# A change to a kernel

A Trainium2 kernel in Tile. Each change is traced through the code before it is run; then its result is given, and at the end why.

## The inputs

From the reference program:

~~~python
kernel_name = 'mk_decoder_preln_d1_seqx_r2_2b562a'
~~~

The reference program's inputs, by name, type and shape:

~~~text
x: float32 [2, 2048, 512]
ctx_1024: float32 [2, 128, 512]
mask_SxS2_bk0: bool [2048, 128]
L0_attn_w_fc: float32 [512, 512]
L0_attn_w_proj: float32 [512, 512]
L0_attn_ln_g: float32 [512]
L0_attn_ln_b: float32 [512]
L0_xattn_Wq: float32 [512, 1024]
L0_xattn_Wk: float32 [512, 1024]
L0_xattn_Wv: float32 [512, 1024]
L0_xattn_Wo: float32 [1024, 512]
L0_ffn_gate_w: float32 [512, 32]
L0_ffn_shared_gate_w: float32 [512, 1024]
L0_ffn_shared_up_w: float32 [512, 1024]
L0_ffn_shared_down_w: float32 [1024, 512]
L0_ffn_routed_gate_w: float32 [32, 512, 1024]
L0_ffn_routed_up_w: float32 [32, 512, 1024]
L0_ffn_routed_down_w: float32 [32, 1024, 512]
~~~

## The kernel

This version passes the check below. Parts that the changes do not touch are left out, as marked.

~~~python
import concourse.bass as bass
import concourse.tile as tile
from concourse import mybir
from contextlib import ExitStack, contextmanager
from itertools import chain, cycle
from concourse.bass import ds
F32 = mybir.dt.float32
FR = mybir.dt.float32r
BF = mybir.dt.bfloat16
I32 = mybir.dt.int32
U32 = mybir.dt.uint32
U8 = mybir.dt.uint8
A = mybir.AluOpType
AF = mybir.ActivationFunctionType
AX = mybir.AxisListType
EN = mybir.EngineType
PSUM = bass.MemoryType.PSUM
DRAM = bass.MemoryType.DRAM
T = 4096
C = 512
E = 32
FI = 1024
EPS = 1e-5
FLT_MAX = 3.4028234663852886e38
CAP = [448, 384] + [256] * 5 + [192] * 4 + [128] * 13 + [64] * 8
BLOCKS = [-(-c // 128) for c in CAP]
BASE = [sum(BLOCKS[:r]) for r in range(E)]
NB = sum(BLOCKS)
NOV = 64
NBLK = NB + NOV
PAIRS = 3
def f32(ap):
    return ap.bitcast(F32)
class Ctx:
    SLOTS = {"A": 8, "B": 8, "C": 6, "D": 6, "E": 4, "F": 8, "G": 4, "H": 3, "I": 2, "J": 2, "K": 2}
    def __init__(self, tc, stack):
        self.tc, self.nc = tc, tc.nc
        enter = stack.enter_context
        self.c = enter(tc.tile_pool(name="c", bufs=1))
        self.sm = enter(tc.tile_pool(name="sm", bufs=3))
        self.raw = enter(tc.tile_pool(name="raw", bufs=6))
        self.W = enter(tc.tile_pool(name="W", bufs=45))
        self.a = enter(tc.tile_pool(name="a", bufs=1))
        self.ps = enter(tc.tile_pool(name="ps", bufs=2, space=PSUM))
    def tile(self, tag, name, dt=F32, shape=(128, 512)):
        return self.a.tile(list(shape), dt, name=name, tag=tag, bufs=self.SLOTS[tag])
    def piece(self, name, shape=(128, 512)):
        return self.W.tile(list(shape), FR, name=name, tag="W")
    def bank(self, tag, name, shape=(128, 512)):
        return self.ps.tile(list(shape), F32, name=name, tag=tag)
    def small(self, name, n=1, dt=F32, bufs=3):
        return self.sm.tile([128, n], dt, name=name, tag=name, bufs=bufs)
    def after(self, *instructions):
        stack = ExitStack()
        for i in instructions:
            stack.enter_context(self.tc.issue_after(i.ins))
        return stack
@contextmanager
def later(g, n):
    g.tc.cur_priority += n
    yield
    g.tc.cur_priority -= n
def split(g, hi, lo, src, lo_engine=None, hi_engine=None):
    if isinstance(lo_engine, cycle):
        lo_engine = next(lo_engine)
    if hi_engine is None:
        g.nc.scalar.copy(hi, src)
    else:
        hi_engine.tensor_copy(hi, src)
    (lo_engine or g.nc.vector).tensor_tensor(lo, src, f32(hi), A.subtract)
def split_steps(g, dram, hi, lo, lo_engine=None):
    for k in range(len(hi)):
        at = 0
        for h, l in zip(hi[k], lo[k]):
            n = h.shape[-1]
            raw = g.raw.tile([128, n], F32, name="raw", tag="raw")
            g.nc.sync.dma_start(raw[:], dram[k * 128:(k + 1) * 128, at:at + n])
            split(g, h, l, raw[:], lo_engine)
            at += n
        if at > 256 or k % 2:
            yield
def weight_steps(g, dram, nk, width, name, lo_engine=None):
    hi, lo = ([[g.piece(name + z)[:] for _ in range(width // 512)] for _ in range(nk)] for z in "hl")
    yield from split_steps(g, dram, hi, lo, lo_engine)
    return hi, lo
def part(w, k, c):
    return w[k][c // 4][:, c % 4 * 128:c % 4 * 128 + 128]
def run(steps):
    try:
        while True:
            next(steps)
    except StopIteration as end:
        return end.value
def rstd(g, var, n, name):
    nc = g.nc
    ve, r0, t, r = (g.small(name + z, n) for z in ("v", "p", "t", "r"))
    nc.vector.tensor_scalar(ve[:], var, EPS, None, A.add)
    g.pow = nc.gpsimd.tensor_tensor(r0[:], ve[:], g.mhalf[:, 0:n], A.pow)
    nc.vector.scalar_tensor_tensor(t[:], r0[:], -0.5, ve[:], A.mult, A.mult)
    nc.vector.tensor_tensor(t[:], t[:], r0[:], A.mult)
    nc.vector.scalar_tensor_tensor(r[:], t[:], 1.5, r0[:], A.add, A.mult)
    return r
def ln_stats(g, xs, name):
    nc = g.nc
    n = len(xs)
    mv = g.sm.tile([128, n, 2], F32, name=name + "m", tag=name + "m")
    for i, x in enumerate(xs):
        s6 = g.small(name + "s", 6)
        nc.vector.bn_stats(s6[:], x)
        nc.vector.bn_aggr(mv[:, i, :], s6[:])
        yield
    return mv, rstd(g, mv[:, :, 1], n, name)
def normalise(g, out, x, mv, rs, i):
    return g.nc.vector.tensor_scalar(out, x, mv[:, i, 0:1], rs[:, i:i + 1], A.subtract, A.mult)
def three(terms):
    (wh, wl), (xh, xl) = terms
    return (wl, xh), (wh, xl), (wh, xh)
def context_steps(g, ctxT, wk, wv, wq, wo, kst, vst):
    nc = g.nc
    pool = nc.gpsimd
    wk2 = yield from weight_steps(g, wk, 4, 1024, "wk", pool)
    ctx = [[g.piece("ctx", (128, 2, 256)) for _ in range(2)] for _ in range(2)]
    c2 = [[c[k // 2][:, k % 2, :] for k in range(4)] for c in ctx]
    yield from split_steps(g, ctxT, *([[c] for c in cs] for cs in c2), pool)
    ks = [g.piece("ks", (128, 2, 256))[:] for _ in range(2)]
    vs = [g.piece("vs", (128, 2, 128))[:] for _ in range(2)]
    for k in ks:
        nc.gpsimd.memset(f32(k), 0.0)
    yield
    for p in range(8):
        o = g.bank("P4", "ck", (128, 256))
        n = 0
        for k in range(4):
            for w, c in three((wk2, c2)):
                nc.tensor.matmul(o[:], part(w, k, p), c[k], start=n == 0, stop=n == 11)
                n += 1
        for b in range(2):
            s = ks[b]
            for h in range(2):
                r = slice(64 * h, 64 * h + 64)
                col = slice(128 * h, 128 * h + 128)
                split(g, s[r, 0, col], s[r, 1, col], o[r, b * 128:(b + 1) * 128])
            nc.sync.dma_start(kst[b, :, p, :, :], f32(s))
        yield
    for c in range(2):
        v = yield from weight_steps(g, wv[:, c * 512:(c + 1) * 512], 4, 512, "wv", pool)
        for b in range(2):
            o = g.bank("P4", "cv")
            n = 0
            for k in range(4):
                for w, x in three((v, c2)):
                    nc.tensor.matmul(o[:], x[k][:, b * 128:(b + 1) * 128], w[k][0], start=n == 0, stop=n == 11)
                    n += 1
            for i in range(4):
                s = vs[i % 2]
                for h in range(2):
                    halves = [s[:, h, 0:64], s[:, h, 64:128]]
                    split(g, halves[h], halves[1 - h], o[:, i * 128 + 64 * h:i * 128 + 64 * h + 64])
                nc.sync.dma_start(vst[b, :, 4 * c + i, :, :], f32(s))
            yield
    g.wq2 = yield from weight_steps(g, wq, 4, 1024, "wq", pool)
    g.wo2 = yield from weight_steps(g, wo, 8, 512, "wo", pool)
def stage0(g, x, wfcT, wpT, lnT, x1, background):
    nc = g.nc
    NT = T // 512
    LAG = 7
    gb = g.c.tile([128, 2, 4], F32, name="gb")
    with later(g, 20):
        nc.sync.dma_start(gb[:], lnT)
    ys, qs = {}, {}
    def prep(t):
        rows = [slice(t * 512 + s * 128, t * 512 + s * 128 + 128) for s in range(4)]
        xt = [g.tile("G", "xt") for _ in rows]
        for v, r in zip(xt, rows):
            nc.sync.dma_start(v[:], x[r, :])
        yield
        mv = g.sm.tile([128, 4, 2], F32, name="am", tag="am")
        for i, v in enumerate(xt):
            s6 = g.small("as", 6)
            nc.vector.bn_stats(s6[:], v[:])
            nc.vector.bn_aggr(mv[:, i, :], s6[:])
            yield
        ve, r0, tt, rs, of = (g.small("a" + z, 8) for z in "vptro")
        nc.vector.tensor_scalar(ve[:, 0:4], mv[:, :, 1], EPS, None, A.add)
        nc.vector.tensor_scalar(ve[:, 4:8], mv[:, :, 1], 1.0 + EPS, EPS * EPS, A.mult, A.add)
        power = nc.gpsimd.tensor_tensor(r0[:], ve[:], g.mhalf[:], A.pow)
        nc.vector.scalar_tensor_tensor(tt[:], r0[:], -0.5, ve[:], A.mult, A.mult)
        nc.vector.tensor_tensor(tt[:], tt[:], r0[:], A.mult)
        nc.vector.scalar_tensor_tensor(rs[:], tt[:], 1.5, r0[:], A.add, A.mult)
        mean = mv[:, :, 0].unsqueeze(1).to_broadcast([128, 2, 4])
        nc.vector.scalar_tensor_tensor(of[:].rearrange("p (a n) -> p a n", a=2), mean, -1.0,
                                       rs[:].rearrange("p (a n) -> p a n", a=2), A.mult, A.mult)
        if t > 0:
            yield
        ys[t] = []
        for i, v in enumerate(xt):
            y = g.tile("C", "y")
            if t == 0 and i % 2:
                g.first = nc.vector.tensor_scalar(y[:], v[:], mv[:, i, 0:1], rs[:, 4 + i:5 + i], A.subtract, A.mult)
            else:
                nc.scalar.activation(y[:], v[:], AF.Identity, bias=of[:, 4 + i:5 + i], scale=rs[:, 4 + i:5 + i])
            ys[t].append(y)
            if i % 2:
                yield
        sc = g.small("bv", 4)
        nc.vector.tensor_scalar(sc[:], rs[:, 0:4], 1.0, None, A.add)
        for i, v in enumerate(xt):
            with g.after(power):
                nc.gpsimd.tensor_scalar(v[:], v[:], sc[:, i:i + 1], of[:, i:i + 1], A.mult, A.add)
            nc.sync.dma_start(x1[rows[i], :], v[:])
            if i % 2:
                yield
    def prep_head(t, h):
        pt = g.bank("P4", "pt")
        for s in range(4):
            nc.tensor.transpose(pt[:, s * 128:(s + 1) * 128], ys[t][s][:, h * 128:(h + 1) * 128], g.ident)
        g.q = nc.scalar.activation(pt[:], pt[:], AF.Identity, bias=gb[:, 1, h:h + 1], scale=gb[:, 0, h:h + 1])
        qh, ql = g.tile("E", "qh", FR), g.tile("F", "ql", FR)
        split(g, qh[:], ql[:], pt[:])
        qs[t, h] = (qh, ql)
    run(prep(0))
    steps = weight_steps(g, wfcT, 4, 512, "kw", cycle((nc.vector, nc.gpsimd)))
    with g.after(g.first):
        kw = run(steps)
    prep_head(0, 0)
    prep_head(0, 1)
    with g.after(g.q):
        vw = run(weight_steps(g, wpT, 4, 512, "vw"))
    prep_head(0, 2)
    prep_head(0, 3)
    P, oT, cur = {}, {}, {}
    def av(t, h, kt):
        p = P.pop((t, h, kt))
        if kt == 0:
            cur["o"] = g.bank("P3", "o")
        o = cur["o"]
        j, rb = divmod(kt, 4)
        for n, (w, y) in enumerate(three(([part(v, rb, j) for v in vw], p))):
            nc.tensor.matmul(o[:], w, y[:], start=kt == 0 and n == 0, stop=kt == 15 and n == 2)
        if kt < 15:
            return
        oT[h] = g.tile("D", "oT")
        nc.scalar.copy(oT[h][:], o[:])
        if h < 3:
            return
        for s in range(4):
            rows = x1[t * 512 + s * 128:t * 512 + s * 128 + 128, :]
            b = g.tile("IJ"[s % 2] if t < NT - 1 else "G", "b")
            nc.sync.dma_start(b[:], rows)
            pt = g.bank("P4", "pt")
            for hh in range(4):
                nc.tensor.transpose(pt[:, hh * 128:(hh + 1) * 128], oT[hh][:, s * 128:(s + 1) * 128], g.ident)
            nc.vector.tensor_tensor(b[:], pt[:], b[:], A.add)
            nc.sync.dma_start(rows, b[:])
    steps = [(t, h, kt) for t in range(NT) for h in range(4) for kt in range(16)]
    marks = []
    for i, (t, h, kt) in enumerate(steps):
        if h == 0 and kt == 2 and t + 1 < NT:
            todo = prep(t + 1)
            next(todo)
        if t + 1 < NT and (h > 0 or kt > 6) and kt % 2:
            with g.after(*marks):
                next(todo, None)
        if t > 0 and h > 0 and kt % 8 == 6:
            with g.after(*marks):
                next(background, None)
        if h > 0 and t + 1 < NT and kt == 12:
            prep_head(t + 1, h - 1)
        if h == 0 and t > 0 and kt == 8:
            prep_head(t, 3)
        s = g.bank(("P1", "P2")[kt % 2], "s")
        j, rb = divmod(kt, 4)
        for n, (w, y) in enumerate(three(([part(k, j, rb) for k in kw], qs[t, h]))):
            nc.tensor.matmul(s[:], w, y[:], start=n == 0, stop=n == 2)
        if i >= LAG:
            av(*steps[i - LAG])
        r = g.tile("K", "rl")
        m0 = nc.scalar.activation(r[:], s[:], AF.Relu)
        apart = i % 8 in (1, 3, 5, 6, 7)
        p = g.tile("H", "p") if apart else s
        m1 = nc.vector.tensor_tensor(p[:], s[:], r[:], A.mult)
        marks = [m0, m1]
        if (t, h, kt) == (NT - 1, 2, 0):
            g.marks = marks
        ph, pl = g.tile("A", "ph", FR), g.tile("B", "pl", FR)
        split(g, ph[:], pl[:], p[:], nc.gpsimd if apart else None, nc.vector if i % 8 == 2 else None)
        P[t, h, kt] = (ph, pl)
    run(background)
    for st in steps[len(steps) - LAG:]:
        av(*st)
def place(t):
    at = t // 4 * 4 + t % 2 * 2 + t % 4 // 2
    return slice(at * 256, at * 256 + 256)
def stage1(g, x1, mask, kst, vst, gate, x2, zT, zF, xs, ef, background):
    nc = g.nc
    NT = T // 256
    yT, Q, PP, PT, V, Z = {}, {}, {}, {}, {}, {}
    def transposed(rows, name, tags="BBEF", banks=("P4", "P4")):
        hi, lo = [], []
        for c in range(2):
            pt = g.bank(banks[c], "tr", (128, 2, 256))
            for k in range(2):
                for s in range(2):
                    nc.tensor.transpose(pt[:, k, s * 128:(s + 1) * 128], rows[s][:, (2 * c + k) * 128:(2 * c + k + 1) * 128], g.ident)
            hi.append(g.tile(tags[c], name + "h", FR, (128, 2, 256)))
            lo.append(g.tile(tags[2 + c], name + "l", FR, (128, 2, 256)))
            split(g, hi[c][:], lo[c][:], pt[:])
        return hi, lo
    def prep(t):
        xt = []
        for s in range(2):
            v = g.raw.tile([128, 512], F32, name="xt", tag="raw")
            nc.sync.dma_start(v[:], x1[t * 256 + s * 128:t * 256 + s * 128 + 128, :])
            xt.append(v)
        mk = g.a.tile([128, 2, 128], U8, name="mk", tag="mk", bufs=2)
        tm = t % 8
        nc.sync.dma_start(mk[:].rearrange("p a n -> p (a n)").bitcast(I32), mask[:, tm * 64:tm * 64 + 64])
        yield
        mv, rs = run(ln_stats(g, [v[:] for v in xt], "a"))
        for i, v in enumerate(xt):
            normalise(g, v[:], v[:], mv, rs, i)
        m = g.a.tile([128, 2, 128], F32, name="m", tag="m", bufs=2)
        nc.vector.tensor_scalar(m[:], mk[:], 1.0, FLT_MAX, A.subtract, A.mult)
        yield
        yT[t] = (*transposed(xt, "y", banks=("P4", "P4") if t else ("P1", "P2")), m)
    with g.after(*g.marks):
        run(prep(0))
    wq2, wo2 = g.wq2, g.wo2
    kt = [g.piece("kt", (128, 2, 256)) for _ in range(8)]
    vt = [g.piece("vt", (128, 2, 2, 128)) for _ in range(4)]
    gw = g.tile("C", "gw", FR, (128, 4, 2 * E))
    graw = g.raw.tile([128, 4, E], F32, name="graw", tag="raw")
    nc.sync.dma_start(graw[:], gate)
    split(g, gw[:, :, 0:E], gw[:, :, E:2 * E], graw[:])
    def load_k(b, q4):
        for p in (2 * q4, 2 * q4 + 1):
            nc.sync.dma_start(f32(kt[p][:]), kst[b, :, p, :, :])
    def load_v(b, q4):
        nc.sync.dma_start(f32(vt[q4][:]), vst[b, :, 2 * q4:2 * q4 + 2, :, :])
    for q4 in range(4):
        load_k(0, q4)
        load_v(0, q4)
    def queries(t, q4):
        hi, lo, m = yT[t]
        o = g.bank("P2", "q", (128, 2, 256))
        for i in range(2):
            p = 2 * q4 + i
            n = 0
            for k in range(4):
                for w, y in three((wq2, (hi, lo))):
                    nc.tensor.matmul(o[:, i, :], part(w, k, p), y[k // 2][:, k % 2, :], start=n == 0, stop=n == 11)
                    n += 1
        qh, ql = g.tile("J", "qh", FR, (128, 2, 256)), g.tile("K", "ql", FR, (128, 2, 256))
        split(g, qh[:], ql[:], o[:])
        Q[t, q4] = (qh, ql)
    def scores(t, q4):
        q2 = Q.pop((t, q4))
        m = yT[t][2]
        out = []
        for s in range(2):
            o = g.bank("P3", "sc")
            for i in range(2):
                p = 2 * q4 + i
                for n, (kk, q) in enumerate(three(((kt[p][:, 0, :], kt[p][:, 1, :]), q2))):
                    nc.tensor.matmul(o[:, i * 256:(i + 1) * 256], q[:, i, s * 128:(s + 1) * 128], kk, start=n == 0, stop=n == 2)
            e = g.tile("A", "e")
            mx, nm, su, ri = (g.small(z, 4, bufs=6) for z in ("mx", "nm", "su", "ri"))
            for h in range(4):
                hs = slice(h * 128, (h + 1) * 128)
                nc.vector.tensor_tensor_reduce(out=e[:, hs], in0=o[:, hs], in1=m[:, s, :], scale=1.0, scalar=-FLT_MAX,
                                               op0=A.add, op1=A.max, accum_out=mx[:, h:h + 1])
            with later(g, 40):
                nc.vector.tensor_scalar(nm[:], mx[:], -0.125, None, A.mult)
                for h in range(4):
                    hs = slice(h * 128, (h + 1) * 128)
                    nc.scalar.activation(e[:, hs], e[:, hs], AF.Exp, bias=nm[:, h:h + 1], scale=0.125, accum_out=su[:, h:h + 1])
                nc.vector.reciprocal(ri[:], su[:])
                e4 = e[:].rearrange("p (h n) -> p h n", h=4)
                nc.gpsimd.tensor_tensor(e4, e4, ri[:].unsqueeze(2).to_broadcast([128, 4, 128]), A.mult)
            out.append(e)
        PP[t, q4] = out
    def turn(t, q4):
        e = PP.pop((t, q4))
        PT[t, q4] = []
        for i in range(2):
            pt = g.bank("P4", "pt", (128, 2, 256))
            for h in range(2):
                for s in range(2):
                    hs = slice((2 * i + h) * 128, (2 * i + h + 1) * 128)
                    nc.tensor.transpose(pt[:, h, s * 128:(s + 1) * 128], e[s][:, hs], g.ident)
            p2 = g.tile("HB"[i], "ph", FR, (128, 2, 256)), g.tile("IA"[i], "pl", FR, (128, 2, 256))
            split(g, p2[0][:], p2[1][:], pt[:])
            PT[t, q4].append(p2)
    def values(t, q4, h):
        p2 = PT[t, q4]
        if h == 0:
            V[t, q4] = g.raw.tile([128, 2, 256], F32, name="v", tag="raw")
        v = V[t, q4]
        av = g.bank("P2", "av", (128, 2, 256))
        for i in range(2):
            for n, x_ in enumerate(p2[i][::-1]):
                nc.tensor.matmul(av[:, i, :], vt[q4][:, i, h, :], x_[:, h, :], start=n == 0, stop=n == 1)
        at, other = slice(64 * h, 64 * h + 64), slice(64 - 64 * h, 128 - 64 * h)
        nc.scalar.copy(v[at], av[other])
        nc.vector.tensor_tensor(v[at], av[at], v[at], A.add)
        if h == 0:
            return
        del PT[t, q4]
        vh, vl = g.tile("C", "vh", FR, (128, 2, 256)), g.tile("D", "vl", FR, (128, 2, 256))
        split(g, vh[:], vl[:], v[:], nc.gpsimd)
        V[t, q4] = (vh, vl)
    def outputs(t, q4):
        if q4 == 0:
            Z[t] = [g.bank("P1", "wo") for _ in range(2)]
        v2 = V.pop((t, q4))
        for s in range(2):
            for i in range(2):
                p = 2 * q4 + i
                for n, (w, y) in enumerate(three((wo2, v2))):
                    nc.tensor.matmul(Z[t][s][:], y[:, i, s * 128:(s + 1) * 128], w[p][0], start=p == 0 and n == 0, stop=p == 7 and n == 2)
    def finish(t):
        z = []
        rows = [slice(t * 256 + s * 128, t * 256 + s * 128 + 128) for s in range(2)]
        for s in range(2):
            v = g.tile("G", "xr")
            nc.sync.dma_start(v[:], x1[rows[s], :])
            z.append(v)
        yield
        for s, o in enumerate(Z.pop(t)):
            nc.vector.tensor_tensor(z[s][:], o[:], z[s][:], A.add)
            nc.sync.dma_start(x2[rows[s], :], z[s][:])
        yield
        mv, rs = run(ln_stats(g, [v[:] for v in z], "b"))
        for i, v in enumerate(z):
            if t >= NT - 2:
                z[i] = g.W.tile([128, 512], F32, name="zn", tag="W")
            normalise(g, z[i][:], v[:], mv, rs, i)
        yield
        z2 = transposed(z, "z", "BBEF" if t < NT - 2 else "JJKK")
        for i in range(2):
            for c in range(2):
                nc.sync.dma_start(zT[i, :, 2 * c:2 * c + 2, place(t)], f32(z2[i][c][:]))
        with later(g, 40):
            for c in range(2 if t > 3 else 0):
                v = g.tile("D", "zf", F32, (128, 2, 256))
                nc.gpsimd.tensor_tensor(v[:], f32(z2[0][c][:]), f32(z2[1][c][:]), A.add)
                nc.sync.dma_start(zF[:, 2 * c:2 * c + 2, place(t)], v[:])
        yield
# ... lines 449 to 454 left out
        ls = g.a.tile([2 * E, 256], F32, name="ls", tag="ls", bufs=1)
# ... lines 456 to 460 left out
        l = g.sm.tile([128, 2, E], F32, name="l", tag="l", bufs=2)
        nc.vector.tensor_copy(l[:], lg[:, :, E:2 * E])
        nc.vector.tensor_tensor(l[:], lg[:, :, 0:E], l[:], A.add)
        m8 = g.sm.tile([128, 2, 8], F32, name="m8", tag="m8")
        i8 = g.sm.tile([128, 2, 8], U32, name="i8", tag="i8")
# ... lines 466 to 473 left out
        for s in range(2):
            nc.scalar.activation(z[s][:], z[s][:], AF.Copy, scale=sg[:, s:s + 1])
            nc.sync.dma_start(xs[rows[s], :], z[s][:])
    steps = [(t, q4) for t in range(NT) for q4 in range(4)]
    pre, post = {}, {}
    def at(i):
        return steps[i] if 0 <= i < len(steps) else None
    def go(d, k, make):
        if 0 <= k < NT:
            if k not in d:
                d[k] = make(k)
            next(d[k], None)
    for _ in range(2):
        go(pre, 1, prep)
    queries(0, 0)
    for i in range(4 * NT + 12):
# ... lines 490 to 505 left out
        if i % 4 != 1:
            go(pre, (i + 2) // 4 + 1, prep)
        for after in (7, 8, 8, 9, 10, 11):
            if i >= after and (i - after) % 4 == 0:
                go(post, (i - after) // 4, finish)
        for _ in range({4 * NT - 2: 5, 4 * NT + 2: 3}.get(i, 0)):
            next(background)
    run(background)
def bc(ap, axis, n):
    k = ap.shape[-1]
    return ap.unsqueeze(axis).to_broadcast([128, n, k] if axis == 1 else [128, k, n])
def route(g, ef, tab, tri, lists, ids, plan, idx):
    nc = g.nc
    V = nc.vector
    room = []
    def small(name, dt=F32, n=E):
        if not room or room[-1][1] + n > 512:
            room.append([g.raw.tile([128, 512], F32, name="small", tag="raw"), 0])
        v, at = room[-1]
        room[-1][1] += n
        return v[:, at:at + n].bitcast(dt)
    def big(name, tag="K"):
        return g.tile(tag, "R_" + name, BF, (128, E, E))
    def table(name, a, b, op, c=None, op2=None, tag="K"):
        w = big(name, tag)
        V.tensor_tensor(w[:], a, b, op)
        if c is not None:
            V.tensor_tensor(w[:], w[:], c, op2)
        return w
    def total(out, w):
        V.tensor_reduce(out, w, AX.X, A.add)
    consts = g.a.tile([128, 256], F32, name="consts", tag="m", bufs=2)
# ... lines 538 to 540 left out
    tri32 = g.tile("K", "tri32", F32, (128, 256))
    nc.sync.dma_start(tri32[:], tri)
    trib = g.tile("K", "trib", BF, (128, 256))
    V.tensor_copy(trib[:], tri32[:])
    yield
    oh = table("oh", bc(io, 1, E), bc(ef[:], 2, E), A.is_equal, tag="J")
    run, n = oh, 1
    while n < E:
        to = big("run", "JK"[n in (1, 4, 16)])
        nc.scalar.copy(to[:, 0:n, :], run[:, 0:n, :])
        V.tensor_tensor(to[:, n:E, :], run[:, n:E, :], run[:, 0:E - n, :], A.add)
        run, n = to, 2 * n
        yield
    pos = [g.tile("G", "pos", F32, (128, 16, E)) for _ in range(2)]
    for hf in range(2):
        o = g.bank("P4", "rt", (128, 16, E))
        first = 1 - hf
        for w, x, t in ((0, oh, 0), (128, run, -1)):
            k = first if w else 0
            nc.tensor.matmul(o[:, k:, :].rearrange("p t e -> p (t e)"), trib[:, w:w + 128],
# ... lines 561 to 564 left out
    o = g.bank("P4", "rt", (128, E))
    nc.tensor.matmul(o[:], trib[:, 128:256], run[:, E - 1, :], start=True, stop=True)
    tot, key, rank = small("tot"), small("key"), small("rank")
    V.tensor_copy(tot[:], o[:])
# ... lines 569 to 603 left out
    for hf in range(2):
# ... lines 605 to 607 left out
        sel = g.tile("K", "sel", F32, (128, 16, E))
        past = g.tile("K", "past", F32, (128, 16, E))
# ... lines 610 to 637 left out
    for t in range(E):
        nc.gpsimd.indirect_dma_start(out=flat[t % 4], out_offset=bass.IndirectOffsetOnAxis(ap=dst[:, t:t + 1], axis=0),
                                     in_=toki[:, t:t + 1], in_offset=None)
        if t % 2:
            yield
    parts = []
    for v in lists:
        parts.append(g.W.tile([128, NBLK], I32, name="list", tag="W"))
# ... lines 646 to 651 left out
def shared_weights(g, wg, wu, wd):
    g.sw = {}
    for name, w in (("g", wg), ("u", wu)):
        g.sw[name] = o = [[], []]
        for k in range(4):
            if k % 2 == 0:
                pair = [g.piece("sw", (128, 2, 256)) for _ in range(2)]
            for z in range(2):
                o[z].append([g.piece("sw")[:], pair[z][:, k % 2, :]])
            yield from split_steps(g, w[k * 128:k * 128 + 128, 0:768], o[0][k:], o[1][k:])
    g.sw["d"] = yield from weight_steps(g, wd[0:768, :], 6, 512, "sd")
PRODUCTS = {1: (0, "A11", "B11"), 2: (0, "A12", "B21"), 3: (2, "S4", "B22"), 4: (1, "A22", "T4"),
            5: (2, "S1", "T1"), 6: (1, "S2", "T2"), 7: (1, "S3", "T3")}
TURN = (1, 6, 5, 7, 2, 4, 3)
INPUTS = {"A11": "EEEE", "S2": "FFFF", "S1": "FFFF", "S3": "AAAA", "A12": "AAAA", "A22": "BBBB", "S4": "BBBB"}
def sums(g, zF, G, out, engine):
# ... lines 668 to 670 left out
    for j in range(2):
        a = {}
        for half in range(2):
            for c in range(2):
                a[half, c] = v = g.W.tile([128, 512], F32, name="zs", tag="W")
# ... lines 676 to 687 left out
class Pairs:
    def __init__(self, g, sgu, wS):
        self.g, self.sgu, self.wS, self.engine = g, sgu, wS, g.nc.vector
    def raw(self, p, k):
        v = self.g.raw.tile([128, 512], F32, name="raw", tag="raw")
        self.g.nc.sync.dma_start(v[:], self.sgu[p, k])
        return v
    def put(self, v, p=None, n=None):
        g = self.g
        hi, lo = g.piece("swh"), g.piece("swl")
        split(g, hi[:], lo[:], v[:], self.engine)
        if n is not None:
            for i, x in enumerate((hi, lo)):
                g.nc.sync.dma_start(self.wS[p, n - 1, i], f32(x[:]))
        return hi, lo
    def minus(self, out, x, y):
        self.engine.tensor_tensor(out[:], x[:], y[:], A.subtract)
    def sums(self, p):
        b12, b22 = self.raw(p, 1), self.raw(p, 3)
        t3 = self.g.raw.tile([128, 512], F32, name="raw", tag="raw")
# ... lines 708 to 720 left out
        yield
    def steps(self, p, w):
        for n in TURN:
            b = PRODUCTS[n][2]
            if b[0] == "B":
                w[b] = self.put(self.raw(p, "11 12 21 22".split().index(b[1:])))
            else:
                w[b] = self.g.piece("swh"), self.g.piece("swl")
                for i in range(2):
                    self.g.nc.sync.dma_start(f32(w[b][i][:]), self.wS[p, int(b[1]) - 1, i])
            yield
def down_weights(g, wd, p, w):
    for c in range(2):
        raw = g.raw.tile([128, 512], F32, name="raw", tag="raw")
        g.nc.sync.dma_start(raw[:], wd[(2 * p + c) * 128:(2 * p + c + 1) * 128, :])
        w[c] = g.piece("dwh"), g.piece("dwl")
        split(g, w[c][0][:], w[c][1][:], raw[:], g.nc.gpsimd)
        yield
def z_tiles(g, name):
    tags = iter(INPUTS[name])
    return [[g.tile(next(tags), "z", FR) for _ in range(2)] for _ in range(2)]
def load_z(g, zT, SUM, G, name, engine):
    z = z_tiles(g, name)
    for j in range(2):
        if name[0] == "S":
            split(g, z[j][0][:], z[j][1][:], SUM[name][j][:], engine)
            continue
        at = G * 1024 + (int(name[1]) - 1) * 512
        for i in range(2):
            g.nc.sync.dma_start(f32(z[j][i][:]), zT[i, :, (int(name[2]) - 1) * 2 + j, at:at + 512])
    return z
def shared(g, zT, zF, x2, out, pairs, wd, routing, rest, rest_weights):
    nc = g.nc
    NG = T // 1024
    Z, H, ACC, SUM = {}, {}, {}, {}
    def plain_up(t, c, z):
# ... lines 757 to 765 left out
        s = g.tile("H", "s")
        nc.scalar.activation(s[:], o[0][:], AF.Silu)
        nc.vector.tensor_tensor(o[1][:], o[1][:], s[:], A.mult)
        hh, hl = g.tile("C", "hh", FR), g.tile("D", "hl", FR)
        split(g, hh[:], hl[:], o[1][:])
        H[t, c] = (hh, hl)
    def plain_down(t, s):
        o = g.bank("P1" if t == 0 and s > 1 else "P4", "d")
        for c in range(2 * PAIRS):
            for n, (w, y) in enumerate(three((g.sw["d"], H[t, c]))):
                nc.tensor.matmul(o[:], y[:, s * 128:(s + 1) * 128], w[c][0], start=c == 0 and n == 0, stop=c == 2 * PAIRS - 1 and n == 2)
        b = g.tile("I", "b")
        nc.sync.dma_start(b[:], x2[rows(0, t, s), :])
        nc.vector.tensor_tensor(b[:], o[:], b[:], A.add)
        nc.sync.dma_start(out[rows(0, t, s), :], b[:])
    def rows(G, half, s):
        at = (4 * G + s // 2 * 2 + half) * 256 + s % 2 * 128
        return slice(at, at + 128)
    def up(G, p, w, between):
# ... lines 785 to 788 left out
        def gate_or_up(x, v, s, half, c):
            if x == 0:
                nc.scalar.activation(s[:], v, AF.Silu)
                return
            engine = nc.gpsimd if (half, c) == (1, 1) else nc.vector
            engine.tensor_tensor(v, v, s[:], A.mult)
            hh, hl = g.tile("C", "hh", FR), g.tile("D", "hl", FR)
            split(g, hh[:], hl[:], v, engine)
            H[G, p, half, c] = hh, hl
        for n in TURN:
            at, a, b = PRODUCTS[n]
            for x in range(2):
# ... lines 801 to 806 left out
                if n == 1:
                    P1[x] = g.tile("G", "p1")
                    nc.scalar.copy(P1[x][:], o[:])
                elif n == 6:
                    U2[x] = g.tile("H", "u2")
                    nc.vector.tensor_tensor(U2[x][:], o[:], P1[x][:], A.add)
                elif n == 7:
                    U3[x] = g.tile("I", "u3")
# ... lines 815 to 820 left out
                elif n == 2:
                    if x == 0:
                        new.append(g.tile("H", "s"))
# ... lines 824 to 831 left out
    def down(G, p, w, half, s):
# ... lines 833 to 837 left out
        if p == 0:
            ACC[half, s] = g.W.tile([128, 512], F32, name="acc", tag="W")
# ... lines 840 to 845 left out
    parts = sums(g, zF, 1, SUM, nc.vector)
    ahead = chain(pairs.sums(0), pairs.sums(1), pairs.steps(0, w))
    for t in range(2):
        z = [[g.tile(("EF", "AB")[t][i], f"z{i}", FR) for _ in range(4)] for i in range(2)]
# ... lines 850 to 852 left out
        for c in range(2 * PAIRS):
# ... lines 854 to 857 left out
            if t == 1 or c > 1:
                next(ahead, None)
                if t == 1 and c < 3:
                    next(ahead, None)
            if t == 1:
                next(parts, None)
    for n in TURN:
        a = PRODUCTS[n][1]
        Z[a] = load_z(g, zT, SUM, 1, a, nc.vector)
        next(ahead, None)
    run(ahead)
    pairs.engine = nc.gpsimd
    steps = [(G, p) for G in range(1, NG) for p in range(PAIRS)]
    before, parts = [lambda s=s: plain_down(1, s) for s in range(4)], None
    for n, (G, p) in enumerate(steps):
        last = n + 1 == len(steps)
        if p == PAIRS - 2 and G + 1 < NG:
            parts = sums(g, zF, G + 1, SUM, nc.gpsimd)
        wn = {}
        ahead = rest_weights if last else pairs.steps(steps[n + 1][1], wn)
        behind = down_weights(g, wd, p, w)
        more = pairs.sums(2) if n == 0 else None
        def between(a):
            next(ahead, None)
            if len(before) < 5:
                next(behind, None)
            if parts:
                next(parts, None)
            if p == PAIRS - 1 and G + 1 < NG:
                Z[a] = load_z(g, zT, SUM, G + 1, a, nc.gpsimd)
            if before:
                before.pop(0)()
            if more:
                next(more, None)
            next(routing, None)
        up(G, p, w, between)
        while before:
            before.pop(0)()
        for _ in ahead:
            pass
        before = [lambda a=(G, p, w, half, s): down(*a) for half in (1, 0) for s in range(4)]
        w = wn
    run(routing)
    rest.load(0)
    while before:
        before.pop(0)()
def rest_weights(g, wg, wu, wd):
    g.rest = {}
    for name, w in (("g", wg), ("u", wu)):
        g.rest[name] = o = [[], []]
        for z in range(2):
            t = [g.piece("rw", (128, 2, 256)) for _ in range(2)]
            o[z] += [[t[k // 2][:, k % 2, :]] for k in range(4)]
        yield from split_steps(g, w[:, 256 * PAIRS:], *o)
    g.rest["d"] = yield from weight_steps(g, wd[256 * PAIRS:, :], 2, 512, "rd")
class Rest:
    def __init__(self, g, zT, out):
        self.g, self.zT, self.out = g, zT, out
        self.Z, self.S, self.H = {}, {}, {}
    def load(self, b):
        g, nc = self.g, self.g.nc
        z = []
        for c in range(2):
            z.append([])
            for i in range(2):
                v = g.tile("E", "z", FR, (128, 2, 256))
                nc.sync.dma_start(f32(v[:]), self.zT[i, :, 2 * c:2 * c + 2, place(b)])
                z[c].append(v)
        self.Z[b] = z
    def product(self, b, which, tag):
        g, nc = self.g, self.g.nc
        p = g.bank(tag, which, (128, 2, 256))
        for i in range(2):
            n = 0
            for k in range(4):
                for w, x in three((g.rest[which], self.Z[b][k // 2])):
                    nc.tensor.matmul(p[:, i, :], part(w, k, i), x[:, k % 2, :], start=n == 0, stop=n == 11)
                    n += 1
        return p
    def gate(self, b):
        g, nc = self.g, self.g.nc
        p = self.product(b, "g", "P2")
        s = g.tile("G", "s", F32, (128, 2, 256))
        nc.scalar.activation(s[:], p[:], AF.Silu)
        self.S[b] = s
    def up(self, b):
        g, nc = self.g, self.g.nc
        p = self.product(b, "u", "P3")
        s = self.S.pop(b)
        nc.vector.tensor_tensor(s[:], p[:], s[:], A.mult)
        hh, hl = g.tile("C", "hh", FR, (128, 2, 256)), g.tile("D", "hl", FR, (128, 2, 256))
        split(g, hh[:], hl[:], s[:])
        self.H[b] = hh, hl
        del self.Z[b]
    def down(self, b):
        g, nc = self.g, self.g.nc
        h = self.H.pop(b)
        for j in range(2):
# ... lines 956 to 961 left out
            v = g.tile("I", "v")
            nc.scalar.copy(v[:], o[:])
            nc.gpsimd.dma_start(self.out[b * 256 + j * 128:b * 256 + j * 128 + 128, :], v[:], accum_op=A.add)
def routed(g, xs, rest, plan, idx, wg, wu, wd, out):
    nc = g.nc
# ... lines 967 to 974 left out
    X, S, HT, W = {}, {}, {}, {}
    turns = {"u": cycle("W"), "d": cycle("A" * 8 + "B" * 8), "raw": cycle("rFrFFrFrFFrFrF")}
    def raw_tile():
        tag = next(turns["raw"])
        return g.raw.tile([128, 512], F32, name="raw", tag="raw") if tag == "r" else g.tile(tag, "raw")
    def piece(name, which):
        tag = next(turns["d" if which == "d" else "u"])
        return g.piece(name)[:] if tag == "W" else g.tile(tag, name, FR)[:]
    def load(r, which):
# ... lines 984 to 989 left out
        for n in range(8):
            k = n if width == 512 else 2 * n % 8 + n // 4
            hi[k], lo[k] = piece("rh", where), piece("rl", where)
            raw = raw_tile()
            rows, cols = (k, 0) if width == 512 else (k // 2, k % 2)
# ... lines 995 to 997 left out
    def gather(b, r, m):
        X[b] = []
        for j in range(-(-m // 128)):
            x = g.tile("H", "x")
            rows = slice(0, min(m, 128))
            nc.gpsimd.indirect_dma_start(out=x[rows], out_offset=None, in_=xs,
                                         in_offset=bass.IndirectOffsetOnAxis(ap=idx[rows, b + j:b + j + 1], axis=0))
            X[b].append(x)
    def turned(x, m, bank, tags):
        for k in range(4):
            nc.tensor.transpose(bank[:, k * m:(k + 1) * m], x[0:m, k * 128:(k + 1) * 128], g.ident[0:m, 0:m])
        hi = g.tile(tags[0], "th", FR, (128, 4, 128))
        if m == 64:
            split(g, hi[:, :, 0:64], hi[:, :, 64:128], bank[:, 0:256].rearrange("p (k n) -> p k n", k=4))
            return (hi,)
        lo = g.tile(tags[1], "tl", FR, (128, 4, 128))
        split(g, hi[:], lo[:], bank[:].rearrange("p (k n) -> p k n", k=4))
        return hi, lo
    def turn(b, r, m, tag="P1"):
# ... lines 1017 to 1021 left out
        for c in range(2):
# ... lines 1023 to 1026 left out
            hi, lo = g.tile("J", "th", FR, (128, 2, 256)), g.tile("K", "tl", FR, (128, 2, 256))
            split(g, hi[:], lo[:], pt[:])
            X[b].append((hi, lo))
    def product(p, x, w):
        n, last = 0, len(x) * (1 + len(x[0][0])) - 1
        for (xk, k), wk in zip(x, w):
            terms = three((wk, xk)) if len(xk) == 2 else [(v, xk[0]) for v in wk[::-1]]
            for v, y in terms:
                nc.tensor.matmul(p[:], y[:, k, :], v, start=n == 0, stop=n == last)
                n += 1
    def up_product(b, r, which, tag):
        hi, lo = W[r][which]
        for n in range(2):
            p = g.bank(tag, which)
            product(p, [(X[b], k) for k in range(4)], [(hi[2 * k + n], lo[2 * k + n]) for k in range(4)])
            yield p
    def both(out, p, n=0):
        at, other = slice(64 * n, 64 * n + 64), slice(64 - 64 * n, 128 - 64 * n)
        nc.scalar.copy(out[at], p[other])
        nc.vector.tensor_tensor(out[at], p[at], out[at], A.add)
    def gate(b, r, m):
        S[b] = []
        for n, p in enumerate(up_product(b, r, "g", "P2")):
            if m == 64:
                if n == 0:
                    S[b].append(g.tile("G", "s"))
                both(S[b][0], p, n)
            else:
                s = g.tile("G", "s")
# ... lines 1056 to 1059 left out
    def up(b, r, m):
        if m == 64:
            u = g.tile("D", "u")
            for n, p in enumerate(up_product(b, r, "u", "P3")):
                both(u, p, n)
            s = S[b][0]
            nc.vector.tensor_tensor(s[:], u[:], s[:], A.mult)
            return
        for s, p in zip(S[b], up_product(b, r, "u", "P3")):
            nc.vector.tensor_tensor(s[:], p[:], s[:], A.mult)
    def hidden(b, r, part):
        if part == 0:
            HT[b] = []
        for q in (2 * part, 2 * part + 1):
            o = []
            for which, tag in (("g", "P2"), ("u", "P3")):
                p = g.bank(tag, which, (128, 2, 256))
                for i in range(2):
                    cols = slice((2 * q + i) % 4 * 128, (2 * q + i) % 4 * 128 + 128)
                    n = 0
                    for k in range(4):
                        piece = 2 * k + q // 2
                        for w, x in three((W[r][which], X[b][k // 2])):
                            nc.tensor.matmul(p[:, i, :], w[piece][:, cols], x[:, k % 2, :], start=n == 0, stop=n == 11)
                            n += 1
                o.append(p)
            s = g.tile("G", "s", F32, (128, 2, 256))
            nc.scalar.activation(s[:], o[0][:], AF.Silu)
            nc.vector.tensor_tensor(s[:], o[1][:], s[:], A.mult)
            hh, hl = g.tile("C", "hh", FR, (128, 2, 256)), g.tile("D", "hl", FR, (128, 2, 256))
            split(g, hh[:], hl[:], s[:])
            HT[b].append((hh, hl))
    def turn_h(b, r, m):
        if m == 64:
# ... lines 1094 to 1098 left out
            for n in range(2):
                h = g.tile("C", "th", FR, (128, 4, 128))
# ... lines 1101 to 1104 left out
    def down(b, r, m):
        h = HT.pop(b)
        hi, lo = W[r]["d"]
        for j in range(-(-m // 128)):
# ... lines 1109 to 1117 left out
            v = g.tile("I", "v")
# ... lines 1119 to 1122 left out
            rows = slice(0, min(m, 128))
            nc.gpsimd.indirect_dma_start(out=out, out_offset=bass.IndirectOffsetOnAxis(ap=idx[rows, b + j:b + j + 1], axis=0),
                                         in_=v[rows], in_offset=None, bounds_check=T - 1, oob_is_err=False, compute_op=A.add)
    left = [(b, None, 256) for b in range(T // 256)]
    blocks = [left.pop(0)]
    for r in order:
        at = 0
        while at < CAP[r]:
            m = next(m for m in (256, 128, 64) if at + m <= CAP[r])
            blocks.append((BASE[r] + at // 128, r, m))
            at += m
# ... lines 1134 to 1137 left out
    def prepare(b, r, m):
        if r is None:
            if b > 0:
                rest.load(b)
        else:
            gather(b, r, m)
    def first(b, r, m):
        if r is None:
            rest.gate(b)
        elif m < 256:
            gate(b, r, m)
        else:
            hidden(b, r, 0)
    def second(b, r, m):
        if r is None:
            rest.up(b)
        elif m < 256:
            up(b, r, m)
        else:
            hidden(b, r, 1)
    def third(b, r, m):
        if r is None:
            rest.down(b)
        else:
            down(b, r, m)
    def turn_x(b, r, m, *tag):
        if r is not None:
            turn(b, r, m, *tag)
    def turn_hidden(b, r, m):
        if r is not None:
            turn_h(b, r, m)
    with later(g, -200):
        prepare(*blocks[0])
        prepare(*blocks[1])
# ... lines 1172 to 1196 left out
def overflow(g, xs, plan, ids, wg, wu, wd, out):
    nc, tc = g.nc, g.tc
    with tc.tile_pool(name="a4", bufs=1) as a, tc.tile_pool(name="ps4", bufs=1, space=PSUM) as ps:
        n = nc.values_load(plan[0:1, 96:97], min_val=0, max_val=NOV)
        with tc.For_i(0, n, 1) as i:
            e = nc.values_load(plan[0:1, ds(i + 32, 1)], engines=[EN.SP], min_val=0, max_val=E - 1)
            ix = a.tile([128, 1], I32, name="ix")
            nc.sync.dma_start(ix[:], ids[:, ds(i + NB, 1)])
            w = []
            for src, nk, width in ((wg, 4, 1024), (wu, 4, 1024), (wd, 8, 512)):
                v = a.tile([128, nk, width], F32, name=f"w{len(w)}")
                nc.sync.dma_start(v[:], src[ds(e, 1), :, :].rearrange("o (k p) d -> p (o k) d", p=128))
                w.append(v)
            x = a.tile([128, C], F32, name="x")
            nc.gpsimd.indirect_dma_start(out=x[:], out_offset=None, in_=xs,
                                         in_offset=bass.IndirectOffsetOnAxis(ap=ix[:, 0:1], axis=0))
            pt = ps.tile([128, 512], F32, name="pt")
            for k in range(4):
                nc.tensor.transpose(pt[:, k * 128:(k + 1) * 128], x[:, k * 128:(k + 1) * 128], g.ident)
            xT = a.tile([128, 512], F32, name="xT")
            nc.vector.tensor_copy(xT[:], pt[:])
            h = a.tile([128, 2, 512], F32, name="h")
            for c in range(2):
                o = []
                for j in range(2):
                    p = ps.tile([128, 512], F32, name=f"p{j}{c}")
# ... lines 1223 to 1227 left out
            ht = a.tile([128, 2, 512], F32, name="ht")
            for c in range(2):
                p = ps.tile([128, 512], F32, name=f"q{c}")
# ... lines 1231 to 1233 left out
            p = ps.tile([128, 512], F32, name="dn")
            for k in range(8):
                nc.tensor.matmul(p[:], ht[:, k // 4, (k % 4) * 128:(k % 4 + 1) * 128], w[2][:, k, :], start=k == 0, stop=k == 7)
            v = a.tile([128, 512], F32, name="v")
            nc.scalar.copy(v[:], p[:])
            nc.gpsimd.indirect_dma_start(out=out, out_offset=bass.IndirectOffsetOnAxis(ap=ix[:, 0:1], axis=0),
                                         in_=v[:], in_offset=None, bounds_check=T - 1, oob_is_err=False, compute_op=A.add)
def constants():
    import numpy as np
    tab = np.zeros((128, 160), np.float32)
    tab[:, 0:64] = np.arange(64)
    tab[:, 64:96] = BASE
    tab[:, 96:128] = CAP
    tab[:, 128:160] = np.arange(32)[None, :] * 128 + np.arange(128)[:, None]
    tri = np.ones((128, 256), np.float32)
    tri[:, 0:128] = np.triu(np.ones((128, 128), np.float32), 1)
    return {"tab": tab, "tri": tri, "ident": np.eye(128, dtype=np.float32)}
def build(tc, I, out):
    from contextlib import ExitStack
    nc = tc.nc
    with ExitStack() as outer:
        const = outer.enter_context(tc.tile_pool(name="k", bufs=1))
        d = outer.enter_context(tc.tile_pool(name="dr", bufs=1, space=DRAM))
        ident = const.tile([128, 128], F32, name="ident")
        plan = const.tile([128, 97], I32, name="plan")
        kst = d.tile([2, 128, 8, 2, 256], F32, name="kst")
        vst = d.tile([2, 128, 8, 2, 128], F32, name="vst")
        x1 = d.tile([T, C], F32, name="x1")
        x2 = d.tile([T, C], F32, name="x2")
        zT = d.tile([2, 128, 4, T], F32, name="zT")
        zF = d.tile([128, 4, T], F32, name="zF")
        wS = d.tile([PAIRS, 4, 2, 128, 512], F32, name="wS")
        xs = d.tile([T + 1, C], F32, name="xs")
        ids = d.tile([128, NBLK], I32, name="ids")
        lists = [d.tile([128, NBLK], I32, name=f"list{n}") for n in range(4)]
        with ExitStack() as inner:
            g = Ctx(tc, inner)
            g.ident = ident[:]
            g.mhalf = g.c.tile([128, 8], F32, name="mhalf")
            nc.gpsimd.memset(g.mhalf[:], -0.5)
            ef = g.c.tile([128, E], F32, name="ef")
            idx = g.c.tile([128, NB], I32, name="idx")
            with later(g, 20):
                nc.sync.dma_start(ident[:], I["ident"])
                empty = g.tile("A", "empty", I32, (128, NBLK))
                nc.gpsimd.memset(empty[:], T)
                for v in lists:
                    nc.sync.dma_start(v[:], empty[:])
            stage0(g, I["x"], I["wfcT"], I["wpT"], I["lnT"], x1,
                   context_steps(g, I["ctxT"], I["wk"], I["wv"], I["wq"], I["wo"], kst, vst))
            zero = g.c.tile([128, 4], F32, name="zero")
            nc.gpsimd.memset(zero[:], 0.0)
            nc.sync.dma_start(xs[T:T + 1, :].rearrange("o (p k) -> (o p) k", p=128), zero[:])
            stage1(g, x1, I["mask"], kst, vst, I["gate"], x2, zT, zF, xs, ef, shared_weights(g, I["sg"], I["su"], I["sd"]))
# ... lines 1288 to 1293 left out
def kernel(x, ctx_1024, mask_SxS2_bk0, L0_attn_w_fc, L0_attn_w_proj, L0_attn_ln_g, L0_attn_ln_b, L0_xattn_Wq, L0_xattn_Wk,
# ... lines 1295 to 1299 left out
    def arr(a):
        return np.ascontiguousarray(a)
    gu = np.stack([np.asarray(w)[:, :256 * PAIRS].reshape(2, 2, 128, PAIRS, 2, 128)
                   for w in (L0_ffn_shared_gate_w, L0_ffn_shared_up_w)])
    arrays = {
        "x": arr(np.asarray(x).reshape(T, C)),
        "ctxT": arr(np.asarray(ctx_1024).reshape(256, C).T),
        "mask": arr(np.asarray(mask_SxS2_bk0).view(np.uint8).reshape(16, 128, 128).transpose(1, 0, 2)).reshape(128, 2048).view(np.int32),
        "wfcT": arr(np.asarray(L0_attn_w_fc).T),
        "wpT": arr(np.asarray(L0_attn_w_proj).T),
        "lnT": arr(np.stack([np.asarray(L0_attn_ln_g).reshape(4, 128).T, np.asarray(L0_attn_ln_b).reshape(4, 128).T], 1)),
        "wq": arr(L0_xattn_Wq), "wk": arr(L0_xattn_Wk), "wv": arr(L0_xattn_Wv), "wo": arr(L0_xattn_Wo),
# ... lines 1312 to 1318 left out
    I = {k: nc.dram_tensor(f"in_{k}", a.shape, mybir.dt.from_np(a.dtype), kind="ExternalInput").ap() for k, a in arrays.items()}
    out = nc.dram_tensor("out_0_dram", (T, C), F32, kind="ExternalOutput").ap()
    with tile.TileContext(nc, schedule_with_timeline_sim=True) as tc:
        build(tc, I, out)
    r = run_bass_kernel_spmd(nc, [{f"in_{k}": a for k, a in arrays.items()}], core_ids=[0])
    return r.results[0]["out_0_dram"].reshape(2, 2048, C)
~~~

## The check

Each version is built for the chip and then run in the instruction-level simulator with its race detector on. The run must end, and the outputs must be finite and agree with the reference within bounds. A version can fail by a data race, a semaphore race, a deadlock, NaN or inf, wrong values, a read of memory that it has not written, or a refusal by the build. The simulator fills memory that was never written with NaN and refuses most reads of bytes that still belong to an earlier tile. Tile gives a tile its slot at its first write; tiles of one tag take their slots in the order in which the code first writes them, while other ready work may be reordered; a deadlock over slots is found when the kernel is built.

## Change 1, to the kernel above

~~~diff
--- before.py
+++ after.py
@@ -219,15 +219,12 @@
         split(g, qh[:], ql[:], pt[:])
         qs[t, h] = (qh, ql)
     run(prep(0))
-    steps = weight_steps(g, wfcT, 4, 512, "kw", cycle((nc.vector, nc.gpsimd)))
+    kw, vw = ([[[g.piece(n + z)[:]] for _ in range(4)] for z in "hl"] for n in ("kw", "vw"))
+    keys, vals = split_steps(g, wfcT, *kw, cycle((nc.vector, nc.gpsimd))), split_steps(g, wpT, *vw)
     with g.after(g.first):
-        kw = run(steps)
+        next(keys)
     prep_head(0, 0)
-    prep_head(0, 1)
-    with g.after(g.q):
-        vw = run(weight_steps(g, wpT, 4, 512, "vw"))
-    prep_head(0, 2)
-    prep_head(0, 3)
+    begin = {1: keys, 2: vals, 3: keys, 5: vals, 6: keys, 8: 1, 9: vals, 11: 2, 12: vals, 14: 3}
     P, oT, cur = {}, {}, {}
     def av(t, h, kt):
         p = P.pop((t, h, kt))
@@ -255,6 +252,12 @@
     steps = [(t, h, kt) for t in range(NT) for h in range(4) for kt in range(16)]
     marks = []
     for i, (t, h, kt) in enumerate(steps):
+        if i in begin:
+            if isinstance(begin[i], int):
+                prep_head(0, begin[i])
+            else:
+                with g.after(*marks):
+                    next(begin[i])
         if h == 0 and kt == 2 and t + 1 < NT:
             todo = prep(t + 1)
             next(todo)
~~~

### Trace

1. The diff, in its order.
 - Hunk 1a: `kw, vw = (...)` makes 16 pieces of tag "W" up front (4 high and 4 low for each matrix, [128,512], FR), none written yet.
 - Hunk 1b: `keys` and `vals` are `split_steps` generators over `wfcT` and `wpT`. One `next(keys)` runs under `g.after(g.first)`, then `prep_head(0, 0)`.
 - Hunk 1c: `prep_head(0,1..3)` and the complete `vw` load are removed from the prologue. The table `begin` is added.
 - Hunk 2: at loop step i, `begin[i]` either calls `prep_head(0, begin[i])` or advances a generator under `g.after(*marks)`. Touched: raw tiles, W pieces, bank tag "P4", tags E and F.

2. Shapes of the new lists. `kw` is `[hi, lo]`, each a list of four one-element lists of a [128,512] access pattern. `weight_steps` with width 512 built the same nesting (`width // 512` = 1). `*kw` therefore supplies `hi` and `lo` to `split_steps`, and `for k in kw` in the scores still passes a half to `part`. The unpacked generator yields exactly two items, so the names bind correctly.

3. How much does one `next` do? In `split_steps`, n = 512, so `at` ends at 512 and `if at > 256 or k % 2: yield` fires for every k. One `next` thus writes one row block k. `keys` is advanced in the prologue and at i = 1, 3, 6: k = 0, 1, 2, 3. `vals` is advanced at i = 2, 5, 9, 12: k = 0, 1, 2, 3. Each generator gets four calls, so no StopIteration is met and every block is written at some point.

4. Key blocks against their readers. The scores read `part(k, j, rb)` with `j, rb = divmod(kt, 4)`, and `part` indexes `w[k]`, so row block j is used. Block 0 is read from i = 0 and written in the prologue. Block 1 is read from i = 4 and written at i = 1. Block 2 is read from i = 8 and written at i = 3. Block 3 is read from i = 12 and written at i = 6. Each write is traced before its first read, so Tile's RAW tracking supplies the waits.

5. Queries against their readers. `qs[0,0]` exists before i = 0. Head 1 is first used at i = 16 and prepared at i = 8; head 2 at i = 32 and i = 11; head 3 at i = 48 and i = 14. Does the later `prep_head(t + 1, h - 1)` mix in? It starts at h = 1, kt = 12, which is i = 28. No conflict of keys arises.

6. Could the delayed heads hold the "C" slots that `prep(1)` needs? `prep(1)` is advanced at i = 2 (loads), then at 7, 9, 11, 13 (one statistic each), then 15 (rstd, then the t > 0 yield). Its first y tiles come at i = 17. The last reader of `ys[0]` is `prep_head(0,3)` at i = 14. Tag "C" has six slots, and the four old tiles have had all their readers traced before the new first writes. For E (four slots), four qh tiles are live by i = 14 and the fifth comes at i = 28, after head 0's last score at i = 15. F has eight slots. Closed.

7. Value blocks against their readers. `LAG = 7`, and `if i >= LAG: av(*steps[i - LAG])`, so at step i the values for kt = i - 7 are multiplied (t = 0, h = 0). There the operand is `part(v, rb, j) for v in vw`: the row block is now rb = kt % 4, not j. By hand:
 - i = 7: kt = 0, rb = 0. Block 0 was written at i = 2.
 - i = 8: kt = 1, rb = 1. Block 1 was written at i = 5.
 - i = 9: kt = 2, rb = 2. Block 2 is written at i = 9, and the `begin` test stands at the top of the loop body, ahead of `av`. In order.
 - i = 10: kt = 3, rb = 3. Block 3 is needed in high and low form. `begin` has no entry for 10, and 11 is `prep_head(0, 2)`. Block 3 is written only at `12: vals`.

8. Does anything else fill `vw[0][3]` and `vw[1][3]` before i = 10? The list comprehension only calls `g.piece(...)[:]`, which writes nothing, and the removed `run(weight_steps(g, wpT, ...))` was what filled them in the prologue. The only remaining writer is `split(g, h, l, raw[:], lo_engine)` for k = 3, run by the fourth `next(vals)`. So three matmuls at i = 10 (terms wl·ph, wh·pl, wh·ph) read pieces with no earlier writer in the trace.

9. Can reordering rescue this? Tile derives its edges from access history: a write traced after a read is a WAR dependency, so the write at i = 12 is held behind the matmuls of i = 10. The slot is given at the first write, which comes later than these reads, so the tile does not own valid bytes when they are issued. The read is premature on every schedule. Whether the builder objects to an unplaced tile or the simulator sees unwritten bytes, the event is a read of memory never written.

10. Remaining places. `marks` is non-empty at i = 1, the first use of `g.after(*marks)`, since i = 0 sets it. `isinstance(begin[i], int)` separates the head numbers from generators properly. The `cycle` engine is resolved by `split`. GpSimd subtracts SBUF tiles only, as its source is `raw`; the Trainium skill's PSUM page bars GpSimd from PSUM, and no PSUM operand appears in that path. P4 banks for the moved heads are Tile-tracked and evacuated inside `prep_head`.

11. Weighing. The key order, head order, slots and operands hold. Value block 3 is read at i = 10 and first written at i = 12, with certainty and independent of timing. A finite wrong result or NaN would only be a consequence of that read, and a builder refusal on the unplaced tile is a smaller possibility. The forecast is failure by a read of a tile not yet written.

Verdict before the run: it reads memory that it has not written, or goes out of bounds (chance of passing: 3 in 100).

### Result

The version read memory that it had not written, or went out of bounds.

~~~text
RuntimeError: Attempt to read data for sbuf tensor vwl_172 (id: 47) accessed memory that's uninitialized
~~~

## Trying a fix

Steps 7 and 8 found this fault. `vwl_172` is a low value piece, and `three` puts the low weight first, so the first matmul of kt = 3 at i = 10 reads it while block 3 waits for `12: vals`. The fourth advance has to come by i = 10.

~~~diff
--- before.py
+++ after.py
@@ -225,5 +225,5 @@
         next(keys)
     prep_head(0, 0)
-    begin = {1: keys, 2: vals, 3: keys, 5: vals, 6: keys, 8: 1, 9: vals, 11: 2, 12: vals, 14: 3}
+    begin = {1: keys, 2: vals, 3: keys, 5: vals, 6: keys, 8: 1, 9: vals, 10: vals, 11: 2, 14: 3}
     P, oT, cur = {}, {}, {}
     def av(t, h, kt):
~~~

The begin test precedes `av`, so block 3 is now traced before its first reader at i = 10. Blocks 0 to 2 stay at i = 2, 5 and 9, and `vals` still gets four advances. The two adjacent loads take two of six raw slots in turn, and the 16 weight pieces fit the 45 slots. Key blocks and heads are also in time. What remains is a small risk of an ordering fault hidden by the first one. Chance of passing: 93 in 100.

The patched version passed the check.

The run confirms that block 3 of the values, filled at i = 10 ahead of `av`, is in time, and that no second fault stood behind it; the patched version was not run on a chip. The patch cures the fault and keeps the spread preload. It gives up the two-step delay of that block. Another place to mend, not run, is the free step 7: with `7: vals, 9: vals` and without the entry `12: vals`, block 2 would be filled at i = 7 and block 3 at i = 9, each before its first read.

## Why change 1 failed

The lag and the reader's index decide the fault. `av(*steps[i - LAG])` with `LAG = 7` and `part(v, rb, j)` needs a new value row block at each of four consecutive steps, so the last two fills may not be spaced past the reads. Before the change, `vw = run(weight_steps(g, wpT, 4, 512, "vw"))` filled all the blocks in the prologue.

On a chip (not run) the matmuls would take whatever bytes lay there as weights and add the products into bank `o`, because the code issues no write of those values before the read. That is harm.

The trace in hindsight. The forecast of failure was right, and steps 7 and 8 decided it: a read with no earlier writer in the trace. The patched version bears them out, since moving that one fill to i = 10 was enough to pass.

Step 9 left open whether the builder or the simulator would object. The message is a refused read of uninitialized data.

To carry over. When a preload is spread over loop steps, list each block's fill step next to its first read step, using the reader's own lag and index (here kt % 4 for values, kt // 4 for keys). The fill must come before that read in the code; the same loop step is enough if the fill stands ahead of the reader.
